# A change to a kernel

A Trainium2 kernel in raw Bass. Each change is traced through the code before it is run; then its result is given, and at the end why.

## The inputs

From the reference program:

~~~python
kernel_name = 'mk_prb_d1_jaxref_r8_0b5f7f'
~~~

The reference program's inputs, by name, type and shape:

~~~text
L0_attn_x: float32 [16, 256, 128]
L0_attn_Wqkv: float32 [128, 384]
L0_attn_bqkv: float32 [384]
L0_attn_Wout: float32 [128, 128]
L0_attn_bout: float32 [128]
L0_attn_omega: float32 [2, 16, 8, 32]
L0_attn_quad_nodes: float32 [2]
L0_attn_quad_weights: float32 [2]
L0_ffn_gamma_x: float32 [128]
L0_ffn_gamma_slot: float32 [128]
L0_ffn_slot_embeds: float32 [8, 64, 128]
L0_ffn_w1: float32 [128, 512]
L0_ffn_w2: float32 [512, 128]
~~~

## The kernel

This version passes the check below. Parts that the changes do not touch are left out, as marked.

~~~python
from contextlib import ExitStack
import concourse.bass as bass
from concourse import mybir
F32 = mybir.dt.float32
F32R = mybir.dt.float32r
F16 = mybir.dt.float16
BF16 = mybir.dt.bfloat16
ALU = mybir.AluOpType
ACT = mybir.ActivationFunctionType
AX_X = mybir.AxisListType.X
B, T, C = 16, 256, 128
# ... lines 12 to 19 stand in the diff
HID = 512
# ... lines 21 to 23 left out
DEN_FLOOR = 1e-6
CLIP = 20.0
LN_EXP = "natural_log_exp_and_others"
def count(b, per, extra):
    i, u = b
    if isinstance(i, int):
        return (2 * i + u) * per + extra
    return i * (2 * per) + (u * per + extra)
# ... lines 32 to 34 left out
def after(eng, sem, value):
    if isinstance(value, int) and value <= 0:
        return
    eng.wait_ge(sem, value)
def hold(eng, sem, value):
    if isinstance(value, int) and value <= 0:
# ... lines 41 to 46 stand in the diff
    return (i + u // 2, u % 2)
# ... lines 48 to 55 left out
def build(nc, x, Wqkv, bqkv, Wout, bout, omega, nodes, weights, gamma_x, gamma_slot, slot_embeds,
          w1, w2, out):
    with ExitStack() as ctx:
        def sb(name, shape, dt=F32):
            return ctx.enter_context(nc.sbuf_tensor(name, shape, dt))
        def pb(name, shape):
            return ctx.enter_context(nc.psum_tensor(name, shape, F32))
        def sem(name):
            return ctx.enter_context(nc.semaphore(name))
# ... lines 65 to 71 stand in the diff
        w1_f = sb("w1_f", [128, HID])
# ... lines 73 to 79 stand in the diff
        gs_bc = sb("gs_bc", [128, 128])
# ... lines 81 to 86 left out
        node_c = sb("node_c", [128, 1])
# ... lines 88 to 93 left out
        coef_pos = sb("coef_pos", [128, 1])
        coef_ln = sb("coef_ln", [128, 1])
        f_bias = sb("f_bias", [128, 1])
        f_low = sb("f_low", [128, 1])
        f_high = sb("f_high", [128, 1])
# ... lines 99 to 110 left out
        qkv = sb("qkv", [128, TILES, 384])
        qk_sq = sb("qk_sq", [128, TILES, 256])
# ... lines 113 to 133 stand in the diff
        slot_rs = sb("slot_rs", [128, 2, 2])
# ... lines 135 to 139 left out
        comb_rs = sb("comb_rs", [128, TILES])
# ... lines 141 to 149 stand in the diff
        x3h = x23[:, 1, :].bitcast(F16)
# ... lines 151 to 156 left out
        d_late = sem("d_late")
# ... lines 158 to 161 left out
        pool_id = sem("pool_id")
        vz_const = sem("vz_const")
# ... lines 164 to 168 left out
        f_root = sem("f_root")
        f_pos = sem("f_pos")
        f_ln = sem("f_ln")
        f_ok = sem("f_ok")
        om_s = sem("om_s")
        se_ss = sem("se_ss")
        se_cl = sem("se_cl")
        se_a = sem("se_a")
# ... lines 177 to 197 left out
        red_ok = sem("red_ok")
# ... lines 199 to 206 stand in the diff
        stq_ok = sem("stq_ok")
        stk_ok = sem("stk_ok")
# ... lines 209 to 227 stand in the diff
        shd_ok = sem("shd_ok")
# ... lines 229 to 238 left out
        ge_ok = sem("ge_ok")
        pr_ok = sem("pr_ok")
        prs_ok = sem("prs_ok")
        fi_ok = sem("fi_ok")
        rf_ok = sem("rf_ok")
        o1_ok = sem("o1_ok")
        o2_ok = sem("o2_ok")
        VE, VL, VY, VT, SS, SM, SL, SY, ST_, NQ, NM, NL, NY, NT, CS, CT_ = range(16)
        block = ctx.enter_context(nc.Block())
        @block.sync
        def _(sp):
# ... lines 250 to 269 left out
            for hl in range(4):
                for r in range(R):
# ... lines 272 to 274 left out
                    sp.dma_start(dst, src).then_inc(d_om, 16)
            load_x((0, 1), T, 0, 0)
            spread(gs_bc, gamma_slot, C).then_inc(d_se, 16)
            sp.dma_start(se_rows[:, :, :], slot_embeds.rearrange("(c p) d -> p c d", p=128)).then_inc(d_se, 16)
# ... lines 279 to 291 stand in the diff
                    store((0, 0), 0, 1)
            with sp.Fori(1, B // 2 - 1) as i:
# ... lines 294 to 300 left out
            for b in range(B - 3, B):
# ... lines 302 to 308 stand in the diff
            pool.memset(ident[:, :], 1.0).then_inc(pool_id, 1)
            pool.memset(causal[:, :], 1.0).then_inc(pool_id, 1)
# ... lines 311 to 331 stand in the diff
                hold(pool, d_x[b[1]], landed(b, 1))
                hold(pool, o1_ok, count(b, 1, -1))
                pool.tensor_tensor(xres[:, b[1], :, :], xin[:, b[1], :, :],
                                   bout_bc[:, :].rearrange("p (a c) -> p a c", a=1).broadcast_to([128, TILES, C]),
                                   ALU.add).then_inc(xr_ok, 1)
# ... lines 337 to 363 stand in the diff
                pool.tensor_tensor(qk_n[:, :, :].rearrange("p j (h d) -> p j h d", d=HD),
                                   qkv[:, :, 0:256].rearrange("p j (h d) -> p j h d", d=HD), rn,
                                   ALU.mult).then_inc(qkn_ok, 1)
            def stack_low(b):
                hold(pool, sthi_ok, count(b, 1, 1))
# ... lines 369 to 387 stand in the diff
                    if s == 2 and nxt:
                        squares(b1)
                    if s == 4 and nxt:
# ... lines 391 to 403 stand in the diff
            def ln_exp(src, log, y, w, done, got):
                nc.scalar.activation(small[:, log, 0:w], small[:, src, 0:w], ACT.Ln).then_inc(done, 1)
                after(act, done, got)
                nc.scalar.activation(small[:, y, 0:w], small[:, log, 0:w], ACT.Exp, scale=-0.5).then_inc(done, 1)
# ... lines 408 to 410 left out
            def sum_squares(b):
                after(act, xn_ok, count(b, 1, 1))
                for j in range(TILES):
                    last = nc.scalar.activation(junk[:, j, :], xn[:, j, :], ACT.Square,
                                                accum_out=small[:, SS, j:j + 1])
                last.then_inc(ss_ok, 1)
# ... lines 417 to 425 left out
            def stack_high(b):
                after(act, qkn_ok, count(b, 1, 1))
                after(act, stt_ok, count(b, 2, 0))
                for q in (0, 2):
                    last = nc.scalar.activation(stack[:, :, q, :],
                                                qk_n[:, :, :].rearrange("p j (h d) -> p (j h) d", d=32), ACT.Copy)
                last.then_inc(sthi_ok, 1)
            def k_stack(b):
                after(act, stt_ok, count(b, 2, 2))
# ... lines 435 to 458 stand in the diff
            def combine_exp(b):
                after(act, shc_ok, count(b, 1, 1))
                nc.scalar.activation(comb_t[:, :, :], x23[:, :, :], ACT.Exp).then_inc(ec_ok, 1)
# ... lines 462 to 499 left out
            nc.scalar.activation(small[:, CT_, 8:12], small[:, CT_, 4:8], ACT.Exp, scale=-0.5).then_inc(se_a, 1)
            sum_squares(b1)
            k_stack(b0)
            rms_root(b1)
# ... lines 504 to 548 stand in the diff
                        rms_root(b2)
                    if s == 7 and nxt:
                        gelu(b)
                        nc.scalar.preload_act_table_set(LN_EXP)
# ... lines 553 to 559 stand in the diff
                ys, ts = small[:, y, 0:w], small[:, t, 0:w]
                nc.vector.scalar_tensor_tensor(ts, ys, -0.5, ys, ALU.mult, ALU.mult).then_inc(done, 1)
# ... lines 562 to 566 left out
            def ln_stats(b):
                after(dve, d_x[b[1]], landed(b, 1))
                for j in range(TILES):
                    last = nc.vector.bn_stats(bn6[:, j, :], xin[:, b[1], j, :])
                last.then_inc(ln_s, 1)
                hold(dve, ln_s, count(b, 3, 1))
                for j in range(TILES):
                    last = nc.vector.bn_aggr(mv[:, j, :], bn6[:, j, :])
                last.then_inc(ln_s, 1)
                after(dve, ln_s, count(b, 3, 2))
                nc.vector.tensor_scalar(small[:, VE, 0:2], mv[:, :, 1], LN_EPS, None, ALU.add).then_inc(ln_s, 1)
            def ln_apply(b):
                after(dve, ln_a, count(b, 2, 2))
                after(dve, ln_s, count(b, 3, 3))
                newton(VE, VY, VT, 2, ln_n, b, 3)
                after(dve, tr_ok, count(b, 1, 0))
                for j in range(TILES):
                    last = nc.vector.tensor_scalar(xn[:, j, :], xin[:, b[1], j, :], mv[:, j, 0:1],
                                                   small[:, VT, j:j + 1], ALU.subtract, ALU.mult)
                last.then_inc(xn_ok, 1)
# ... lines 587 to 590 left out
            def rms_apply(b):
                after(dve, rms_a, count(b, 2, 2))
                after(dve, ss_cl, count(b, 1, 1))
                newton(SM, SY, ST_, 2, rms_n, b, 3)
                after(dve, sl_ok, count(b, 1, -1))
                for j in range(TILES):
                    last = nc.vector.scalar_tensor_tensor(xg[:, b[1], j, 0:C], xn[:, j, :], small[:, ST_, j:j + 1],
                                                          gx_rt[:, :], ALU.mult, ALU.mult)
                last.then_inc(xg_ok, 1)
            def xt_low(b):
                after(dve, xth_ok, count(b, 1, 1))
# ... lines 602 to 608 stand in the diff
                    last = nc.vector.tensor_tensor(qkv[:, j, :], x01[:, j, 0:384], bqkv_bc[:, :], ALU.add)
                last.then_inc(qkvs_ok, 1)
# ... lines 611 to 620 left out
                newton(NM, NY, NT, 64, qk_nw, b, 3)
# ... lines 622 to 668 stand in the diff
# ... lines 669 to 684 left out
            def add_experts(b):
# ... lines 686 to 690 left out
                for j in range(TILES):
                    last = nc.vector.scalar_tensor_tensor(ffn_res[:, j, :], v[:, j, 0:C], comb_rs[:, j:j + 1],
                                                          xres[:, b[1], j, :], ALU.mult, ALU.add)
                last.then_inc(o1_ok, 1)
            def add_attention(b):
                after(dve, wo_ok, count(b, 1, 1))
# ... lines 697 to 703 stand in the diff
            dve.wait_ge(d_rows, 32)
            nc.vector.tensor_scalar(gx_rt[:, :], gx_bc[:, :], float(C) ** 0.5, None, ALU.mult).then_inc(gx_s, 1)
# ... lines 706 to 712 left out
            nc.vector.tensor_tensor(wqkv_lo[:, :], wqkv_f[:, :], wqkv_hi[:, :].bitcast(F32),
                                    ALU.subtract).then_inc(wq_split, 1)
            xt_low(b0)
            dve.wait_ge(d_feat, 16 * 5)
            nc.vector.tensor_scalar(node_b2[:, :], node_b[:, :], 0.0, 2.0, ALU.max, ALU.mult)
            nc.vector.tensor_scalar(weight_pos[:, :], weight_c[:, :], 0.0, 1.0 / M, ALU.max, ALU.mult).then_inc(f_in, 1)
            nc.vector.tensor_scalar(f_low[:, :], node_c[:, :], -CLIP, None, ALU.add)
            nc.vector.tensor_scalar(f_high[:, :], node_c[:, :], CLIP, None, ALU.add)
            qkv_bias(b0)
            dve.wait_ge(f_root, 1)
            nc.vector.tensor_scalar(coef_pos[:, :], coef[:, :], 1e-30, None, ALU.max).then_inc(f_pos, 1)
            dve.wait_ge(d_om, 16 * 8)
            for r in range(R):
                v = omega_f[:, :, :].rearrange("p a (h r m) -> p (a h) r m", h=2, r=R)[:, :, r, :]
                last = nc.vector.tensor_scalar(v, v, om_scale[:, r:r + 1], None, ALU.mult)
# ... lines 728 to 735 left out
            nc.vector.tensor_tensor(omega_st[64:96, :, :], omega_f[:, :, :], omega_st[0:32, :, :],
                                    ALU.subtract).then_inc(om_s, 1)
            dve.wait_ge(f_ln, 1)
            nc.vector.tensor_tensor(f_bias[:, :], coef_ln[:, :], node_c[:, :], ALU.subtract).then_inc(f_ok, 1)
            dve.wait_ge(d_se, 32)
            nc.vector.tensor_scalar(gs_rt[:, :], gs_bc[:, :], float(C) ** 0.5, None, ALU.mult).then_inc(gs_s, 1)
            dve.wait_ge(se_ss, 1)
            nc.vector.tensor_scalar(small[:, CT_, 0:4], small[:, CS, 0:4], NORM_FLOOR, None, ALU.max).then_inc(se_cl, 1)
            ln_apply(b1)
# ... lines 745 to 753 left out
            for c in range(NCH):
                last = nc.vector.scalar_tensor_tensor(se_n[:, c, :], se_rows[:, c, :], small[:, CT_, 12 + c:13 + c],
                                                      gs_rt[:, :], ALU.mult, ALU.mult)
# ... lines 757 to 763 stand in the diff
# ... lines 764 to 766 left out
            nc.vector.tensor_tensor(w1_lo[:, :], w1_f[:, :], w1_hi[:, :].bitcast(F32), ALU.subtract).then_inc(w1_split, 1)
            def row(b, first, nxt, nxt2):
# ... lines 769 to 784 stand in the diff
                        slots_low(b)
                        if nxt:
                            q_stack(b1)
# ... lines 788 to 828 stand in the diff
        def _(pe):
            def three(dst, a_hi, a_lo, w_hi, w_lo, start, stop):
                for i, (a, w) in enumerate(((a_hi, w_hi), (a_hi, w_lo), (a_lo, w_hi))):
                    mm = nc.tensor.matmul(dst, a, w, start=start and i == 0, stop=stop and i == 2,
                                          skip_group_check=True)
                return mm
            def transposes(b):
# ... lines 836 to 840 left out
                for j in range(TILES):
                    mm = nc.tensor.transpose(x01[:, 0, 256 + 128 * j:384 + 128 * j], xg[:, b[1], j, 0:C],
                                             ident[:, :])
                mm.then_inc(tr_ok, 1)
# ... lines 845 to 850 stand in the diff
                          True, True).then_inc(qkv_ok, 1)
            def stacks(b):
# ... lines 853 to 855 left out
                for k, bank in enumerate((x2h, x3h)):
                    for g in range(4):
                        for j in range(TILES):
                            mm = nc.tensor.transpose(bank[0:96, 256 * g + 128 * j:256 * g + 128 * j + 128],
                                                     stack[:, 8 * j + 4 * k + g, :, :].rearrange("p a d -> p (a d)"),
                                                     ident16[:, :])
                    mm.then_inc(stt_ok, 1)
            def project(b, p):
                after(pe, stq_ok, count(b, 1, 1))
                after(pe, stk_ok, count(b, 1, 1))
                after(pe, cl_ok, count(b, 8, p))
                g = p // 2
                for k in range(2):
                    mm = nc.tensor.matmul(p_feat[:, T * k:T * k + T], omega_st[:, p, :],
                                          stack_t[:, b[1], k, T * g:T * g + T], start=True, stop=True)
# ... lines 871 to 929 stand in the diff
                               c % 2 == 0, False)
                mm.then_inc(lg_ok, 1)
# ... lines 932 to 981 left out
            def combine(b):
                after(pe, prs_ok, count(b, 1, 1))
                after(pe, ec_ok, count(b, 1, 1))
                for j in range(TILES):
                    for c in range(NCH):
                        mm = nc.tensor.matmul(x23[:, 0, 129 * j:129 * j + 129], comb_t[:, c, 128 * j:128 * j + 128],
                                              proc[:, c, :], start=(c == 0), stop=(c == NCH - 1),
                                              skip_group_check=True)
                mm.then_inc(fi_ok, 1)
# ... lines 991 to 1006 left out
            def row(b, first, nxt, nxt2):
                b1, bp = step(b, 1), step(b, -1)
                for s in range(8):
                    scores(b, s)
                    if s == 0:
                        if not first:
                            context(bp, 7)
                        if nxt:
# ... lines 1015 to 1031 stand in the diff
                            pe.wait_ge(d_late, 16 * LATE)
# ... lines 1033 to 1048 left out
            run_rows(pe, row)
# ... lines 1050 to 1056 stand in the diff
        'L0_ffn_slot_embeds', 'L0_ffn_w1', 'L0_ffn_w2']
# ... lines 1058 to 1075 left out
~~~

## The check

Each version is built for the chip and then run in the instruction-level simulator with its race detector on. The run must end, and the outputs must be finite and agree with the reference within bounds. A version can fail by a data race, a semaphore race, a deadlock, NaN or inf, wrong values, a read of memory that it has not written, or a refusal by the build. The simulator fills memory that was never written with NaN and refuses most reads of bytes that still belong to an earlier tile.

## Change 1, to the kernel above

~~~diff
--- before.py
+++ after.py
@@ -12,8 +12,8 @@
 HEADS, HD = 16, 8
 R, M = 2, 32
 PAIRS = HEADS // 2
-GROUPS = 4
-GP = PAIRS // GROUPS
+QUADS = 4
+FULL = 6
 TILES = T // 128
 SLOTS = 512
 NCH = SLOTS // 128
@@ -41,6 +41,8 @@
         return
     eng.wait_ge(sem, value)
     eng.nop(nofuse=True)
+def v_col(a):
+    return (HD + 1) * (a % 3)
 def step(b, k):
     i, u = b
     u += k
@@ -65,7 +67,7 @@
         ident = sb("ident", [128, 128])
         ident16 = sb("ident16", [128, 128], F16)
         neg_ident = sb("neg_ident", [128, 128], BF16)
-        causal = sb("causal", [128, 128])
+        causal = sb("causal", [128, 384])
         wqkv_f = sb("wqkv_f", [128, 384])
         wqkv_hi = sb("wqkv_hi", [128, 384], F32R)
         wqkv_lo = sb("wqkv_lo", [128, 384], F32R)
@@ -73,7 +75,7 @@
         w1_hi = sb("w1_hi", [128, HID], F32R)
         w1_lo = sb("w1_lo", [128, HID], F32R)
         w2_sb = sb("w2_sb", [128, MCH, 128])
-        wout_sb = sb("wout_sb", [128, 2, 128])
+        wout_sb = sb("wout_sb", [128, 128])
         bqkv_bc = sb("bqkv_bc", [128, 384])
         bout_bc = sb("bout_bc", [128, 128])
         gx_bc = sb("gx_bc", [128, 128])
@@ -113,21 +115,15 @@
         qk_n = sb("qk_n", [128, TILES, 256])
         stack = sb("stack", [128, 16, 3, 32], F16)
         stack_t = sb("stack_t", [96, 2, 2, 1024], F16)
-        vw_all = sb("vw_all", [128, 16, GP, 128], F32R)
-        vw_hi = sb("vw_hi", [128, 16, GP, 128], F32R)
-        kf = sb("kf", [128, 4, T])
-        qf = sb("qf", [128, 4, 2, T])
-        arg = sb("arg", [128, 2, 512])
-        s_mask = sb("s_mask", [128, 2, 4, 128])
-        sd_hi = sb("sd_hi", [128, 2, 4, 128], F32R)
-        sd_lo = sb("sd_lo", [128, 2, 4, 128], F32R)
-        so_hi = sb("so_hi", [128, 2, 2, 128], F32R)
-        so_lo = sb("so_lo", [128, 2, 2, 128], F32R)
-        ctx_sb = sb("ctx_sb", [128, 512])
-        num = sb("num", [128, 2, T])
-        den = sb("den", [128, 2, T])
-        rden = sb("rden", [128, 2, T])
-        attn_t = sb("attn_t", [128, 2, T])
+        vw = sb("vw", [128, 2, TILES, HEADS, 32])
+        feat = sb("feat", [128, 4, 2 * T])
+        arg = sb("arg", [128, 2, 2 * T])
+        s_sb = sb("s_sb", [128, 2, 2, 384])
+        ctx_sb = sb("ctx_sb", [128, 2, T])
+        den = sb("den", [128, TILES, HEADS])
+        rden = sb("rden", [128, TILES, HEADS])
+        attn = sb("attn", [128, TILES, C])
+        attn_t = sb("attn_t", [128, T])
         maxima = sb("maxima", [128, 6], BF16)
         disp = sb("disp", [128, TILES, SLOTS])
         comb_t = sb("comb_t", [128, NCH, T])
@@ -141,9 +137,9 @@
         ffn_res = sb("ffn_res", [128, TILES, C])
         out_sb = sb("out_sb", [128, 2, TILES, C])
         p_feat = pb("p_feat", [128, 512])
-        p_diag = pb("p_diag", [128, 4, 128])
-        p_off = pb("p_off", [128, 512])
-        p_ctx = pb("p_ctx", [128, 2, 2, 128])
+        p_sa = pb("p_sa", [128, 512])
+        p_sb = pb("p_sb", [128, 512])
+        p_ctx = pb("p_ctx", [128, 2, T])
         x01 = pb("x01", [128, 2, 512])
         x23 = pb("x23", [128, 2, 512])
         x2h = x23[:, 0, :].bitcast(F16)
@@ -199,8 +195,7 @@
         qk_a = sem("qk_a")
         qk_nw = sem("qk_nw")
         qkn_ok = sem("qkn_ok")
-        vh_ok = sem("vh_ok")
-        vl_ok = sem("vl_ok")
+        v_ok = sem("v_ok")
         sthi_ok = sem("sthi_ok")
         stlo_ok = sem("stlo_ok")
         stt_ok = sem("stt_ok")
@@ -209,19 +204,19 @@
         ft_ok = sem("ft_ok")
         cl_ok = sem("cl_ok")
         fe_ok = sem("fe_ok")
-        scd_ok = sem("scd_ok")
-        sco_ok = sem("sco_ok")
-        sm_ok = sem("sm_ok")
-        sdh_ok = sem("sdh_ok")
-        sdl_ok = sem("sdl_ok")
-        sdl7_ok = sem("sdl7_ok")
-        soh_ok = sem("soh_ok")
-        sol_ok = sem("sol_ok")
+        sa_ok = sem("sa_ok")
+        sb_ok = sem("sb_ok")
+        ea_ok = sem("ea_ok")
+        eb_ok = sem("eb_ok")
+        mb_ok = sem("mb_ok")
         cx_ok = sem("cx_ok")
         cs_ok = sem("cs_ok")
-        nd_ok = sem("nd_ok")
+        ct_ok = sem("ct_ok")
+        dn_ok = sem("dn_ok")
         rd_ok = sem("rd_ok")
         at_ok = sem("at_ok")
+        ab_ok = sem("ab_ok")
+        as_ok = sem("as_ok")
         wo_ok = sem("wo_ok")
         lg_ok = sem("lg_ok")
         mx_ok = sem("mx_ok")
@@ -279,13 +274,7 @@
             sp.dma_start(w1_f[:, :], w1).then_inc(d_w1, 16)
             spread(bout_bc, bout, C).then_inc(d_bo, 16)
             sp.dma_start(w2_sb[:, :, :], w2.rearrange("(c p) d -> p c d", p=128)).then_inc(d_late, 16)
-            wv = Wout.rearrange("(a g q u d) n -> a g u q d n", a=2, g=2, q=GP, u=2)
-            for half in range(2):
-                for g in range(2):
-                    for u in range(2):
-                        for hl in range(2):
-                            a = 64 * g + 32 * u + 16 * hl
-                            sp.dma_start(wout_sb[a:a + 16, half, :], wv[half, g, u]).then_inc(d_late, 16)
+            sp.dma_start(wout_sb[:, :], Wout).then_inc(d_late, 16)
             for u in range(2):
                 load_x((1, u), (2 + u) * T, 1 + u, 1 + u)
                 if u:
@@ -302,7 +291,7 @@
                 store((0, b % 2), b * T, b + 1)
             for u in range(2):
                 sp.wait_ge(d_out[u], 8 * B)
-        LATE = 1 + 16
+        LATE = 2
         @block.gpsimd
         def _(pool):
             pool.memset(omega_f[:, :, :], 0.0).then_inc(om_zero, 1)
@@ -311,21 +300,20 @@
             pool.wait_ge(pool_id, 2)
             pool.affine_select(out=ident[:, :], in_=ident[:, :], compare_op=ALU.is_equal, fill=0.0, base=0,
                                pattern=[[-1, 128]], channel_multiplier=1).then_inc(pool_id, 1)
-            pool.affine_select(out=causal[:, :], in_=causal[:, :], compare_op=ALU.is_ge, fill=0.0, base=0,
-                               pattern=[[1, 128]], channel_multiplier=-1).then_inc(pool_id, 1)
+            pool.affine_select(out=causal[:, 0:128], in_=causal[:, 0:128], compare_op=ALU.is_ge, fill=0.0, base=0,
+                               pattern=[[1, 128]], channel_multiplier=-1)
+            pool.affine_select(out=causal[:, 256:384], in_=causal[:, 256:384], compare_op=ALU.is_ge, fill=0.0,
+                               base=0, pattern=[[1, 128]], channel_multiplier=-1).then_inc(pool_id, 1)
             pool.wait_ge(pool_id, 4)
             pool.tensor_copy(ident16[:, :], ident[:, :])
             pool.tensor_scalar(neg_ident[:, :], ident[:, :], -1.0, None, ALU.mult).then_inc(pool_id, 1)
-            pool.memset(qf[:, :, :, :], 0.0)
             pool.memset(xg[:, :, :, C:C + 1], 1.0)
             pool.memset(proc[:, :, C:C + 1], 1.0)
-            pool.memset(vw_all[:, :, :, :].bitcast(F32), 0.0)
-            pool.memset(vw_hi[:, :, :, :].bitcast(F32), 0.0).then_inc(vz_const, 1)
+            pool.memset(vw[:, :, :, :, :], 0.0).then_inc(vz_const, 1)
             pool.wait_ge(vz_const, 1)
-            for vw in (vw_all, vw_hi):
-                for q in range(GP):
-                    v = vw[:, :, q, 64:128].bitcast(F32).rearrange("p a (h c) -> p a h c", c=16)
-                    last = pool.memset(v[:, :, :, 8 * q:8 * q + 8], 1.0)
+            for a in range(4):
+                one = v_col(a) + HD
+                last = pool.memset(vw[:, :, :, QUADS * a:QUADS * a + QUADS, one:one + 1], 1.0)
             last.then_inc(vz_const, 1)
             pool.wait_ge(vz_const, 2)
             def residual(b):
@@ -337,27 +325,15 @@
             def squares(b):
                 hold(pool, qkvs_ok, count(b, 1, 1))
                 pool.tensor_tensor(qk_sq[:, :, :], qkv[:, :, 0:256], qkv[:, :, 0:256], ALU.mult).then_inc(sq_ok, 1)
-            def placed(vw, b, j, q, col):
-                a = 8 * b[1] + 4 * j
-                v = vw[:, a:a + 4, q, :].rearrange("p g (u c) -> p g u c", c=32)
-                return v[:, :, 0:2, col + 8 * q:col + 8 * q + 8]
-            def v_of(j, q):
-                return qkv[:, j, 256:384].rearrange("p (g q u d) -> p g q u d", g=GROUPS, q=GP, u=2)[:, :, q]
-            def place_v_high(b):
+            def place_v(b):
                 hold(pool, qkvs_ok, count(b, 1, 1))
                 hold(pool, cx_ok, count(b, 8, -8))
-                for vw in (vw_all, vw_hi):
-                    for j in range(TILES):
-                        for q in range(GP):
-                            last = pool.tensor_copy(placed(vw, b, j, q, 0), v_of(j, q))
-                last.then_inc(vh_ok, 1)
-            def place_v_low(b):
-                hold(pool, vh_ok, count(b, 1, 1))
-                for j in range(TILES):
-                    for q in range(GP):
-                        last = pool.tensor_tensor(placed(vw_all, b, j, q, 16), v_of(j, q),
-                                                  placed(vw_all, b, j, q, 0).bitcast(F32), ALU.subtract)
-                last.then_inc(vl_ok, 1)
+                for a in range(4):
+                    heads = slice(QUADS * a, QUADS * a + QUADS)
+                    c = 256 + 32 * a
+                    last = pool.tensor_copy(vw[:, b[1], :, heads, v_col(a):v_col(a) + HD],
+                                            qkv[:, :, c:c + 32].rearrange("p j (h d) -> p j h d", d=HD))
+                last.then_inc(v_ok, 1)
             def qk_apply(b):
                 hold(pool, qk_nw, count(b, 3, 3))
                 rn = small[:, NT, :].rearrange("p (j h a) -> p j h a", j=2, a=1).broadcast_to([128, 2, 32, HD])
@@ -369,19 +345,17 @@
                 hold(pool, qkn_ok, count(b, 1, 1))
                 pool.tensor_tensor(stack[:, :, 1, :], qk_n[:, :, :].rearrange("p j (h d) -> p (j h) d", d=32),
                                    stack[:, :, 0, :], ALU.subtract).then_inc(stlo_ok, 1)
-            def diag_low(b, p):
-                hold(pool, sdh_ok, count(b, 8, p + 1))
-                hold(pool, sm_ok, count(b, 8, p + 1))
-                hold(pool, cx_ok, count(b, 8, p - 1))
-                pool.tensor_tensor(sd_lo[:, p % 2, :, :], s_mask[:, p % 2, :, :],
-                                   sd_hi[:, p % 2, :, :].bitcast(F32), ALU.subtract).then_inc(sdl_ok, 1)
+            def mask_b(b, p):
+                hold(pool, eb_ok, count(b, 8, p + 1))
+                v = s_sb[:, p % 2, 1, :].rearrange("p (a t) -> p a t", t=128)[:, 0:3:2, :]
+                m = causal[:, 0:128].rearrange("p (a t) -> p a t", a=1).broadcast_to([128, 2, 128])
+                pool.tensor_tensor(v, v, m, ALU.mult).then_inc(mb_ok, 1)
             pool.wait_ge(d_bo, 16)
             residual((0, 0))
             squares((0, 0))
             qk_apply((0, 0))
             stack_low((0, 0))
-            place_v_high((0, 0))
-            place_v_low((0, 0))
+            place_v((0, 0))
             def row(b, first, nxt, nxt2):
                 b1 = step(b, 1)
                 for s in range(8):
@@ -391,13 +365,10 @@
                         qk_apply(b1)
                     if s == 5 and nxt:
                         stack_low(b1)
-                    if s < 7:
-                        diag_low(b, s)
+                    mask_b(b, s)
                     if s == 2 and nxt:
                         residual(b1)
-                        place_v_high(b1)
-                    if s == 5 and nxt:
-                        place_v_low(b1)
+                        place_v(b1)
             run_rows(pool, row)
         @block.scalar
         def _(act):
@@ -435,24 +406,20 @@
                 nc.scalar.activation(stack_t[:, b[1], 1, :], x3h[0:96, :], ACT.Copy).then_inc(stk_ok, 1)
             def feature_exp(b, p):
                 after(act, cl_ok, count(b, 8, p + 1))
-                after(act, scd_ok, count(b, 8, p - 3))
-                nc.scalar.activation(kf[:, p % 4, :], arg[:, p % 2, T:2 * T], ACT.Exp, bias=f_bias[:, 0:1])
-                for h in range(2):
-                    a = slice(64 * h, 64 * h + 64)
-                    last = nc.scalar.activation(qf[a, p % 4, h, :], arg[a, p % 2, 0:T], ACT.Exp, bias=f_bias[a, 0:1])
-                last.then_inc(fe_ok, 1)
-            def off_high(b, p):
-                after(act, sco_ok, count(b, 8, p + 1))
+                after(act, sb_ok, count(b, 8, p - 3))
+                nc.scalar.activation(feat[:, p % 4, :], arg[:, p % 2, :], ACT.Exp, bias=f_bias[:, 0:1]).then_inc(fe_ok, 1)
+            def evac_b(b, p):
+                after(act, sb_ok, count(b, 8, p + 1))
                 after(act, cx_ok, count(b, 8, p - 1))
-                nc.scalar.activation(so_hi[:, p % 2, :, :], p_off[:, 0:256], ACT.Copy).then_inc(soh_ok, 1)
-            def diag_high(b, p):
-                after(act, sm_ok, count(b, 8, p + 1))
-                after(act, cx_ok, count(b, 8, p - 1))
-                nc.scalar.activation(sd_hi[:, p % 2, :, :], s_mask[:, p % 2, :, :], ACT.Copy).then_inc(sdh_ok, 1)
+                nc.scalar.activation(s_sb[:, p % 2, 1, :], p_sb[:, 0:384], ACT.Copy).then_inc(eb_ok, 1)
             def ctx_copy(b, g):
-                after(act, cx_ok, count(b, 8, GP * g + GP))
-                after(act, nd_ok, count(b, GROUPS, g))
-                nc.scalar.activation(ctx_sb[:, :], p_ctx[:, :, :, :], ACT.Copy).then_inc(cs_ok, 1)
+                after(act, cx_ok, count(b, 8, (FULL, PAIRS)[g]))
+                after(act, ct_ok, count(b, 1, 0))
+                nc.scalar.activation(ctx_sb[:, g, :], p_ctx[:, g, :], ACT.Copy).then_inc(cs_ok, 1)
+            def attn_copy(b):
+                after(act, ab_ok, count(b, 1, 1))
+                after(act, wo_ok, count(b, 1, 0))
+                nc.scalar.activation(attn_t[:, :], x23[:, 1, 0:T], ACT.Copy).then_inc(as_ok, 1)
             def dispatch_exp(b):
                 after(act, shd_ok, count(b, 1, 1))
                 nc.scalar.activation(disp[:, :, :], x01[:, :, :], ACT.Exp).then_inc(ed_ok, 1)
@@ -504,45 +471,42 @@
             act.wait_ge(se_t, 1)
             nc.scalar.activation(se_hi[:, :], x01[:, 0, :], ACT.Copy).then_inc(se_h, 1)
             act.wait_ge(f_ok, 1)
-            act.wait_ge(vz_const, 1)
             feature_exp(b0, 0)
             def row(b, first, nxt, nxt2):
                 b1, b2, bp = step(b, 1), step(b, 2), step(b, -1)
                 for s in range(8):
                     if s == 1 and not first:
                         proc_copy(bp)
+                    if s == 2 and not first:
+                        attn_copy(bp)
                     if s == 4:
                         dispatch_exp(b)
-                    if s == 3:
+                    if s == 7:
                         ctx_copy(b, 0)
-                    if s == 7:
-                        ctx_copy(b, 2)
                     if s == 6:
                         slots_high(b)
                         if nxt:
                             k_stack(b1)
                     if s == 7 and not nxt:
                         gelu(b)
-                    off_high(b, s)
-                    if s == 6 and nxt2:
-                        sum_squares(b2)
                     if s < 7:
                         feature_exp(b, s + 1)
                     elif nxt:
                         feature_exp(b1, 0)
+                    evac_b(b, s)
+                    if s == 6 and nxt2:
+                        sum_squares(b2)
                     if s == 0:
                         if not first:
-                            ctx_copy(bp, 3)
+                            ctx_copy(bp, 1)
                         if nxt:
                             xt_high(b1)
-                    diag_high(b, s)
                     if s == 2 and nxt:
                         qk_root(b1)
                     if s == 4:
                         if nxt:
                             stack_high(b1)
                         combine_exp(b)
-                        ctx_copy(b, 1)
                         if nxt2:
                             ln_root(b2)
                     if s == 6 and nxt2:
@@ -553,7 +517,8 @@
             run_rows(act, row)
             last_row = (B // 2 - 1, 1)
             proc_copy(last_row)
-            ctx_copy(last_row, 3)
+            ctx_copy(last_row, 1)
+            attn_copy(last_row)
         @block.vector
         def _(dve):
             def newton(src, y, t, w, done, base, extra):
@@ -602,7 +567,7 @@
                 nc.vector.tensor_tensor(xt_lo[:, b[1], :], x01[:, 0, :], xt_hi[:, b[1], :].bitcast(F32),
                                         ALU.subtract).then_inc(xtl_ok, 1)
             def qkv_bias(b):
-                after(dve, vl_ok, count(b, 1, 0))
+                after(dve, v_ok, count(b, 1, 0))
                 after(dve, qkn_ok, count(b, 1, 0))
                 for j in range(TILES):
                     after(dve, qkv_ok, count(b, 2, j + 1))
@@ -622,47 +587,35 @@
             def q_stack(b):
                 after(dve, stt_ok, count(b, 2, 1))
                 nc.vector.tensor_copy(stack_t[:, b[1], 0, :], x2h[0:96, :]).then_inc(stq_ok, 1)
-            def clip_arg(b, p):
+            def clip(b, p):
                 after(dve, ft_ok, count(b, 8, p + 1))
                 after(dve, fe_ok, count(b, 8, p - 1))
                 nc.vector.tensor_scalar(arg[:, p % 2, :], p_feat[:, :], f_low[:, 0:1], f_high[:, 0:1], ALU.max,
                                         ALU.min).then_inc(cl_ok, 1)
-            def mask(b, p):
-                after(dve, scd_ok, count(b, 8, p + 1))
-                if p == 1:
-                    after(dve, sdl7_ok, count(b, 1, 0))
-                else:
-                    after(dve, sdl_ok, count(b, 7, p - 1))
-                nc.vector.tensor_tensor(s_mask[:, p % 2, :, :], p_diag[:, :, :],
-                                        causal[:, :].rearrange("p (a t) -> p a t", a=1).broadcast_to([128, 4, 128]),
-                                        ALU.mult).then_inc(sm_ok, 1)
-            def last_diag_low(b):
-                after(dve, sdh_ok, count(b, 8, 8))
-                after(dve, sm_ok, count(b, 8, 8))
-                after(dve, cx_ok, count(b, 8, 6))
-                nc.vector.tensor_tensor(sd_lo[:, 1, :, :], s_mask[:, 1, :, :], sd_hi[:, 1, :, :].bitcast(F32),
-                                        ALU.subtract).then_inc(sdl7_ok, 1)
-            def off_low(b, p):
-                after(dve, soh_ok, count(b, 8, p + 1))
+            def evac_a(b, p):
+                after(dve, sa_ok, count(b, 8, p + 1))
                 after(dve, cx_ok, count(b, 8, p - 1))
-                nc.vector.tensor_tensor(so_lo[:, p % 2, :, :], p_off[:, 0:256],
-                                        so_hi[:, p % 2, :, :].bitcast(F32), ALU.subtract).then_inc(sol_ok, 1)
-            def ctx_gather(b, g):
-                after(dve, cs_ok, count(b, GROUPS, g + 1))
-                after(dve, at_ok, count(b, 2, g // 2 - 1))
-                for u in range(2):
-                    a, h = 64 * (g % 2) + 32 * u, slice(T * u, T * u + T)
-                    nc.vector.tensor_copy(num[a:a + 32, g // 2, :], ctx_sb[32 * u:32 * u + 32, h])
-                    last = nc.vector.tensor_scalar(den[a:a + 32, g // 2, :], ctx_sb[64 + 32 * u:96 + 32 * u, h],
-                                                   DEN_FLOOR, None, ALU.max)
-                last.then_inc(nd_ok, 1)
-            def ctx_norm(b, half):
-                after(dve, nd_ok, count(b, GROUPS, 2 * half + 2))
-                nc.vector.reciprocal(rden[:, half, :], den[:, half, :]).then_inc(rd_ok, 1)
-                after(dve, rd_ok, count(b, 2, half + 1))
-                after(dve, wo_ok, count(b, 1, 0))
-                nc.vector.tensor_tensor(attn_t[:, half, :], num[:, half, :], rden[:, half, :],
-                                        ALU.mult).then_inc(at_ok, 1)
+                nc.vector.tensor_tensor(s_sb[:, p % 2, 0, :], p_sa[:, 0:384], causal[:, :], ALU.mult).then_inc(ea_ok, 1)
+            def ctx_norm(b):
+                after(dve, ct_ok, count(b, 1, 1))
+                t = x01[:, 1, :].rearrange("p (g j q r) -> p g j q r", g=2, j=TILES, q=QUADS)
+                for j in range(TILES):
+                    last = nc.vector.tensor_scalar(
+                        den[:, j, 0:12].rearrange("p (a q) -> p q a", q=QUADS),
+                        t[:, 0, j, :, HD:HD + 19:9], DEN_FLOOR, None, ALU.max)
+                nc.vector.tensor_scalar(den[:, :, 12:16], t[:, 1, :, :, HD], DEN_FLOOR, None,
+                                        ALU.max).then_inc(dn_ok, 1)
+                after(dve, dn_ok, count(b, 1, 1))
+                nc.vector.reciprocal(rden[:, :, :], den[:, :, :]).then_inc(rd_ok, 1)
+                after(dve, rd_ok, count(b, 1, 1))
+                after(dve, ab_ok, count(b, 1, 0))
+                for a in range(4):
+                    rows = t[:, a // 3, :, :, v_col(a):v_col(a) + HD]
+                    rn = rden[:, :, QUADS * a:QUADS * a + QUADS].rearrange("p j (q d) -> p j q d", d=1).broadcast_to(
+                        [128, TILES, QUADS, HD])
+                    last = nc.vector.tensor_tensor(
+                        attn[:, :, 32 * a:32 * a + 32].rearrange("p j (q d) -> p j q d", d=HD), rows, rn, ALU.mult)
+                last.then_inc(at_ok, 1)
             def token_maxima(b):
                 after(dve, lg_ok, count(b, 2, 1))
                 nc.vector.tensor_reduce(maxima[:, 4:6], x01[:, :, :], AX_X, ALU.max)
@@ -697,7 +650,7 @@
                 after(dve, o1_ok, count(b, 1, 1))
                 after(dve, d_out[b[1]], landed(b, 0))
                 nc.vector.tensor_tensor(out_sb[:, b[1], :, :],
-                                        x23[:, 1, 0:256].rearrange("p (j c) -> p j c", j=2), ffn_res[:, :, :],
+                                        x23[:, 1, 256:512].rearrange("p (j c) -> p j c", j=2), ffn_res[:, :, :],
                                         ALU.add).then_inc(o2_ok, 1)
             b0, b1 = (0, 0), (0, 1)
             ln_stats(b0)
@@ -757,7 +710,7 @@
             last.then_inc(se_ok, 1)
             q_stack(b0)
             ss_floor(b1)
-            clip_arg(b0, 0)
+            clip(b0, 0)
             dve.wait_ge(se_h, 1)
             nc.vector.tensor_tensor(se_lo[:, :], x01[:, 0, :], se_hi[:, :].bitcast(F32), ALU.subtract).then_inc(se_l, 1)
             rms_apply(b1)
@@ -769,16 +722,15 @@
                 b1, b2, bp = step(b, 1), step(b, 2), step(b, -1)
                 for s in range(8):
                     if s == 1:
-                        if not first:
-                            ctx_gather(bp, 3)
                         if nxt:
                             xt_low(b1)
+                        if not first:
+                            ctx_norm(bp)
                     if s == 2:
                         if nxt:
                             qkv_bias(b1)
                         if not first:
                             add_experts(bp)
-                            add_attention(bp)
                     if s == 5:
                         slots_norm(b)
                     if s == 6:
@@ -788,41 +740,29 @@
                     if s == 3:
                         token_maxima(b)
                     if s < 7:
-                        clip_arg(b, s + 1)
+                        clip(b, s + 1)
                     elif nxt:
-                        clip_arg(b1, 0)
+                        clip(b1, 0)
                     if s == 3:
                         slot_maxima(b)
-                    if s == 0 and not first:
-                        ctx_norm(bp, 0)
-                    off_low(b, s)
-                    mask(b, s)
-                    if s == 1 and not first:
-                        ctx_norm(bp, 1)
+                    evac_a(b, s)
+                    if s == 2 and not first:
+                        add_attention(bp)
                     if s == 2 and nxt:
                         qk_norms(b1)
                     if s == 3 and nxt:
                         qk_newton(b1)
-                    if s == 4:
-                        ctx_gather(b, 0)
-                        if nxt2:
-                            ln_stats(b2)
-                    if s == 5:
-                        ctx_gather(b, 1)
-                        if nxt2:
-                            ln_apply(b2)
+                    if s == 4 and nxt2:
+                        ln_stats(b2)
+                    if s == 5 and nxt2:
+                        ln_apply(b2)
                     if s == 6 and nxt2:
                         ss_floor(b2)
-                    if s == 7:
-                        last_diag_low(b)
-                        if nxt2:
-                            rms_apply(b2)
-                        ctx_gather(b, 2)
+                    if s == 7 and nxt2:
+                        rms_apply(b2)
             run_rows(dve, row)
             last_row = (B // 2 - 1, 1)
-            ctx_norm(last_row, 0)
-            ctx_gather(last_row, 3)
-            ctx_norm(last_row, 1)
+            ctx_norm(last_row)
             add_experts(last_row)
             add_attention(last_row)
         @block.tensor
@@ -845,6 +785,7 @@
             def qkv_product(b):
                 after(pe, xtl_ok, count(b, 1, 1))
                 after(pe, xth_ok, count(b, 1, 1))
+                after(pe, at_ok, count(b, 1, -1))
                 for j in range(TILES):
                     sl = slice(128 * j, 128 * j + 128)
                     three(x01[:, j, 0:384], xt_hi[:, b[1], sl], xt_lo[:, b[1], sl], wqkv_hi[:, :], wqkv_lo[:, :],
@@ -871,59 +812,65 @@
                 mm.then_inc(ft_ok, 1)
             def scores(b, p):
                 after(pe, fe_ok, count(b, 8, p + 1))
-                after(pe, sm_ok, count(b, 8, p))
-                after(pe, soh_ok, count(b, 8, p))
-                after(pe, sol_ok, count(b, 8, p))
-                q, k = qf[:, p % 4, :, :], kf[:, p % 4, :]
-                nc.tensor.matmul(p_off[:, 0:256], k[:, 0:128], q[:, :, 128:256], start=True,
-                                 stop=True).then_inc(sco_ok, 1)
-                nc.tensor.matmul(p_diag[:, 0:2, :], k[:, 0:128], q[:, :, 0:128], start=True, stop=True)
-                nc.tensor.matmul(p_diag[:, 2:4, :], k[:, 128:256], q[:, :, 128:256], start=True,
-                                 stop=True).then_inc(scd_ok, 1)
+                after(pe, ea_ok, count(b, 8, p))
+                after(pe, eb_ok, count(b, 8, p))
+                for kt in range(TILES):
+                    for u, (bank, done) in enumerate(((p_sa, sa_ok), (p_sb, sb_ok))):
+                        f = feat[64 * u:64 * u + 64, p % 4, :]
+                        mm = nc.tensor.matmul(bank[:, T * kt:T * kt + T - 128 * kt],
+                                              f[:, T + 128 * kt:T + 128 * kt + 128], f[:, 128 * kt:T],
+                                              start=True, stop=True, skip_group_check=True)
+                        if kt == 1:
+                            mm.then_inc(done, 1)
             def context(b, p):
-                g, q, x = p // GP, p % GP, p % 2
-                after(pe, sdh_ok, count(b, 8, p + 1))
-                if p < 7:
-                    after(pe, sdl_ok, count(b, 7, p + 1))
-                else:
-                    after(pe, sdl7_ok, count(b, 1, 1))
-                after(pe, soh_ok, count(b, 8, p + 1))
-                after(pe, sol_ok, count(b, 8, p + 1))
-                after(pe, vh_ok, count(b, 1, 1))
-                after(pe, vl_ok, count(b, 1, 1))
-                if q == 0:
-                    after(pe, cs_ok, count(b, GROUPS, g))
-                t0, t1 = 8 * b[1] + g, 8 * b[1] + 4 + g
-                lo, hi = p_ctx[:, :, 0, :], p_ctx[:, :, 1, :]
-                products = ((lo, t0, sd_hi[:, x, 0:2, :], sd_lo[:, x, 0:2, :]),
-                            (hi, t0, so_hi[:, x, :, :], so_lo[:, x, :, :]),
-                            (hi, t1, sd_hi[:, x, 2:4, :], sd_lo[:, x, 2:4, :]))
-                for i, (dst, t, s_hi, s_lo) in enumerate(products):
-                    nc.tensor.matmul(dst, vw_all[:, t, q, :], s_hi, start=(q == 0 and i == 0), stop=False,
-                                     skip_group_check=True)
-                    mm = nc.tensor.matmul(dst, vw_hi[:, t, q, :], s_lo, start=False, stop=(q == GP - 1 and i != 1),
-                                          skip_group_check=True)
+                after(pe, ea_ok, count(b, 8, p + 1))
+                after(pe, mb_ok, count(b, 8, p + 1))
+                after(pe, v_ok, count(b, 1, 1))
+                if p == 0:
+                    after(pe, cs_ok, count(b, 2, 0))
+                if p == FULL:
+                    after(pe, cs_ok, count(b, 2, 1))
+                a = p // 2
+                for kt in range(TILES):
+                    for u in range(2):
+                        q = 2 * (p % 2) + u
+                        mm = nc.tensor.matmul(p_ctx[32 * q:32 * q + 32, p // FULL, 128 * kt:T],
+                                              vw[:, b[1], kt, QUADS * a + q, :],
+                                              s_sb[:, p % 2, u, T * kt:T * kt + T - 128 * kt],
+                                              start=(kt == 0 and a % 3 == 0), stop=(kt == 1 and a in (2, 3)),
+                                              skip_group_check=True)
                 mm.then_inc(cx_ok, 1)
+            def ctx_transposed(b):
+                after(pe, cs_ok, count(b, 2, 2))
+                after(pe, ge_ok, count(b, 2, 1))
+                for g in range(2):
+                    for j in range(TILES):
+                        o = 256 * g + 128 * j
+                        mm = nc.tensor.transpose(x01[:, 1, o:o + 128], ctx_sb[:, g, 128 * j:128 * j + 128], ident[:, :])
+                mm.then_inc(ct_ok, 1)
+            def attn_back(b):
+                after(pe, at_ok, count(b, 1, 1))
+                after(pe, prs_ok, count(b, 1, 1))
+                for j in range(TILES):
+                    mm = nc.tensor.transpose(x23[:, 1, 128 * j:128 * j + 128], attn[:, j, :], ident[:, :])
+                mm.then_inc(ab_ok, 1)
             def attention_out(b):
-                after(pe, prs_ok, count(b, 1, 1))
-                for half in range(2):
-                    after(pe, at_ok, count(b, 2, half + 1))
-                    for j in range(TILES):
-                        mm = nc.tensor.matmul(x23[:, 1, 128 * j:128 * j + 128],
-                                              attn_t[:, half, 128 * j:128 * j + 128], wout_sb[:, half, :],
-                                              start=(half == 0 and j == 0), stop=(half == 1), skip_group_check=True)
+                after(pe, as_ok, count(b, 1, 1))
+                for j in range(TILES):
+                    mm = nc.tensor.matmul(x23[:, 1, 256 + 128 * j:384 + 128 * j], attn_t[:, 128 * j:128 * j + 128],
+                                          wout_sb[:, :], start=True, stop=True, skip_group_check=True)
                 mm.then_inc(wo_ok, 1)
             def logits(b, nxt):
                 if nxt:
                     after(pe, qkvs_ok, count(b, 1, 2))
                 after(pe, ge_ok, count(b, 2, 0))
-                after(pe, o1_ok, count(b, 1, 0))
-                after(pe, o2_ok, count(b, 1, 0))
                 hi, lo = xt_hi[:, b[1], 256:512], xt_lo[:, b[1], 256:512]
                 for j in range(TILES):
                     sl = slice(128 * j, 128 * j + 128)
                     mm = three(x01[:, j, :], hi[:, sl], lo[:, sl], se_hi[:, :], se_lo[:, :], True, False)
                 mm.then_inc(lg_ok, 1)
+                after(pe, o1_ok, count(b, 1, 0))
+                after(pe, o2_ok, count(b, 1, 0))
                 for c in range(NCH):
                     sl = slice(128 * c, 128 * c + 128)
                     mm = three(x23[:, c // 2, T * (c % 2):T * (c % 2) + T], se_hi[:, sl], se_lo[:, sl], hi, lo,
@@ -1015,17 +962,20 @@
                             transposes(b1)
                         if not first:
                             processed(bp)
-                    if s == 1:
-                        if nxt:
-                            qkv_product(b1)
-                        if not first:
-                            combine(bp)
+                            ctx_transposed(bp)
+                    if s == 1 and not first:
+                        combine(bp)
+                    if s == 2 and not first:
+                        attention_out(bp)
                     if s == 4:
                         slot_sums(b)
                     if s > 0:
                         context(b, s - 1)
-                    if s == 1 and not first:
-                        attention_out(bp)
+                    if s == 1:
+                        if not first:
+                            attn_back(bp)
+                        if nxt:
+                            qkv_product(b1)
                     if s == 2:
                         if first:
                             pe.wait_ge(w1_split, 2)
@@ -1050,7 +1000,9 @@
             last_row = (B // 2 - 1, 1)
             processed(last_row)
             context(last_row, 7)
+            ctx_transposed(last_row)
             combine(last_row)
+            attn_back(last_row)
             attention_out(last_row)
 _INS = ['L0_attn_x', 'L0_attn_Wqkv', 'L0_attn_bqkv', 'L0_attn_Wout', 'L0_attn_bout', 'L0_attn_omega',
         'L0_attn_quad_nodes', 'L0_attn_quad_weights', 'L0_ffn_gamma_x', 'L0_ffn_gamma_slot',
~~~

### Trace

1. The hunks in order:
 - Constants: QUADS=4, FULL=6; `v_col(a)` gives 0, 9, 18, 0.
 - Buffers: causal grows to 384 columns; wout_sb is one [128,128]. vw, feat, s_sb, ctx_sb, den, attn and attn_t replace the hi/lo sets.
 - PSUM: p_sa, p_sb and p_ctx [128,2,T] replace p_diag, p_off and the old p_ctx.
 - Semaphores: v, sa, sb, ea, eb, mb, ct, dn, ab and as come in; the sd/so/sm/nd family goes.
 - SP: Wout in one DMA, LATE=2.
 - Pool: two causal selects, vw setup, place_v, mask_b.
 - ACT: feature_exp, evac_b, ctx_copy, attn_copy, new order.
 - DVE: evac_a, ctx_norm, output columns 256:512.
 - PE: scores, context, ctx_transposed, attn_back, attention_out; `qkv_product` gains an at_ok wait; logits moves its o1/o2 waits.

2. PSUM space. p_feat, p_sa, p_sb and p_ctx take 2 KiB each (p_ctx: 2·256·4 = 2048 bytes). x01 and x23 take two banks each, so eight in all. SBUF shrinks, by the removed vw pair among others.

3. Setup. pool_id: two memsets give 2, the ident select 3, the second causal select 4; `wait_ge(pool_id, 4)` matches. Columns 128:256 stay 1. The score layout is kt=0 at 0:256 (diagonal, then full) and kt=1 at 256:384 (diagonal), so the mask fits. vw is zeroed (vz_const 1), then the ones go to columns 8, 17, 26, 8 (vz_const 2). The dropped `act.wait_ge(vz_const, 1)` guarded the qf zeros; feat is written whole by the Exp, so nothing needs it. The late load is w2 plus Wout, two increments, equal to LATE.

4. Head mapping. Context uses a=p//2, q=2(p%2)+u, head 4a+q = 2p+u. place_v copies qkv columns 256+32a as four heads of 8. attn columns are 32a+8q+d, which is natural order, so plain Wout fits.

5. Scores. For u=0 the rows are 0:64 into p_sa; for u=1 they are 64:128 into p_sb. Do two row tiles share a bank? No, each has its own; the Trainium skill's PSUM page says different row tiles cannot access the same bank at the same time. Rewriting the banks waits on `ea_ok` and `eb_ok` count p. feat slot p%4 is rewritten after `sb_ok` p-3, that is, after scores p-4.

6. Context flags. p=0 starts quadrants 0 and 1, p=1 starts 2 and 3; kt=1 then accumulates on 128:256. For a=1 and 2 start is False and the zero columns of vw add nothing to other heads. At p=6 and 7 start clears the bits of the bank in each quadrant; does this spoil group 0? Its sums are finished and only bits are cleared, as the PSUM page of the Trainium skill says. The bank is shared, though: ACT copies group 0 while PE could write group 1. `if p == FULL: after(pe, cs_ok, count(b, 2, 1))` orders them, and p=0 waits for both copies of the previous row.

7. s_sb. evac_a and evac_b wait for cx_ok p-1, so the slot's user p-2 is done. mask_b holds eb_ok p+1 and multiplies blocks 0 and 2 in place; context waits ea_ok and mb_ok. vw half b[1]: `hold(pool, cx_ok, count(b, 8, -8))` covers the row two back.

8. ctx_norm shapes. Transposes put 256g+128j+32q+r in x01 bank 1. `HD:HD + 19:9` is 8, 17, 26, three entries, matching den as [128,4,3]. Group 1 gives [128,2,4] for heads 12 to 15. The multiply has [128,2,4,8] on all operands, one from PSUM. dn_ok, rd_ok and ab_ok order the stages.

9. x01 bank 1. ctx_transposed waits only `ge_ok` 1 of 2; gelu and processed are left out, and processed precedes it on PE. The next writer, qkv_product(b1), waits at_ok count(b1,1,-1), which is the rows through bp. On the last row without qkv_product, attn_back waits the same at_ok before logits. Logits' x01 half lost the o1/o2 waits, but those guard x23, and they still stand before its x23 half.

10. x23 bank 1. attn_back writes 0:256 after prs_ok and at_ok; ACT copies; attention_out waits as_ok and writes 256:512; add_attention reads those after wo_ok. The ACT read and the PE write are ordered. attn_t is rewritten after wo_ok of the previous row, and ctx_sb after ct_ok.

11. Is there a cycle at s=0? PE's ctx_transposed(bp) needs ctx_copy(bp,1), which on ACT follows feature_exp(b,1) and evac_b(b,0). feature_exp(b,1) needs clip(b,1), hence project(b,1). The project call is in left-out lines after context. If it ran one step ahead, at the end of step 0, the ring would close; two steps ahead leaves it open. The printed order puts clip(b,s+1) before evac_a(b,s), and k_stack(b1) and q_stack(b1) early in s=6, which fits two steps ahead. The call itself cannot be read, so no cycle is shown.

12. Middle steps under that reading. s=1: ctx_norm(bp) has ct_ok from s=0 and feeds attn_back and qkv_product. s=2: attn_copy leads ACT, attention_out follows, and add_attention comes after clip(b,3) and evac_a(b,2). Logits' o2 wait then resolves, as scores(b,2) is already issued. Pool's squares(b1) waits qkvs_ok from DVE s=2; context(b,1) needs only mask_b(b,1). s=7: ctx_copy(b,0) has cx_ok 6 from context(b,5) in s=6, before context(b,6) asks for it. The tails on PE, ACT and DVE match in order.

13. Weighing. No printed line shows a fault. The riskiest new access is the group 0 copy from the bank that group 1 shares, closed by the `p == FULL` wait. The residual risk is a deadlock through the unseen place of project. The forecast is a pass.

Verdict before the run: it passes the check (chance of passing: 77 in 100).

### Result

The version passed the check. It also gave the right result on a Trainium2 chip.

## Why change 1 passed

A near version produced NaN or inf:

~~~text
NonfiniteError: dt.float32@p_feat_set:[[512, 128], [1, 512]]_acted has 286 nonfinite elements, 0.4364013671875%
~~~

From that version to this one (the hunks that bear on the fault; 6 others are left out):

~~~diff
--- before.py
+++ after.py
@@ -407,7 +406,7 @@
                 nc.scalar.activation(stack_t[:, b[1], 1, :], x3h[0:96, :], ACT.Copy).then_inc(stk_ok, 1)
             def feature_exp(b, p):
-                after(act, ft_ok, count(b, 8, p + 1))
+                after(act, cl_ok, count(b, 8, p + 1))
                 after(act, sb_ok, count(b, 8, p - 3))
-                nc.scalar.activation(feat[:, p % 4, :], p_feat[:, :], ACT.Exp, bias=f_bias[:, 0:1]).then_inc(fe_ok, 1)
+                nc.scalar.activation(feat[:, p % 4, :], arg[:, p % 2, :], ACT.Exp, bias=f_bias[:, 0:1]).then_inc(fe_ok, 1)
             def evac_b(b, p):
                 after(act, sb_ok, count(b, 8, p + 1))
@@ -590,7 +589,8 @@
                 nc.vector.tensor_copy(stack_t[:, b[1], 0, :], x2h[0:96, :]).then_inc(stq_ok, 1)
             def clip(b, p):
-                after(dve, fe_ok, count(b, 8, p + 1))
-                f = feat[:, p % 4, :]
-                nc.vector.tensor_scalar(f, f, f_low[:, 0:1], f_high[:, 0:1], ALU.max, ALU.min).then_inc(cl_ok, 1)
+                after(dve, ft_ok, count(b, 8, p + 1))
+                after(dve, fe_ok, count(b, 8, p - 1))
+                nc.vector.tensor_scalar(arg[:, p % 2, :], p_feat[:, :], f_low[:, 0:1], f_high[:, 0:1], ALU.max,
+                                        ALU.min).then_inc(cl_ok, 1)
             def evac_a(b, p):
                 after(dve, sa_ok, count(b, 8, p + 1))
@@ -670,4 +670,6 @@
             nc.vector.tensor_scalar(node_b2[:, :], node_b[:, :], 0.0, 2.0, ALU.max, ALU.mult)
             nc.vector.tensor_scalar(weight_pos[:, :], weight_c[:, :], 0.0, 1.0 / M, ALU.max, ALU.mult).then_inc(f_in, 1)
+            nc.vector.tensor_scalar(f_low[:, :], node_c[:, :], -CLIP, None, ALU.add)
+            nc.vector.tensor_scalar(f_high[:, :], node_c[:, :], CLIP, None, ALU.add)
             qkv_bias(b0)
             dve.wait_ge(f_root, 1)
@@ -689,7 +691,4 @@
             dve.wait_ge(f_ln, 1)
             nc.vector.tensor_tensor(f_bias[:, :], coef_ln[:, :], node_c[:, :], ALU.subtract).then_inc(f_ok, 1)
-            dve.wait_ge(f_pos, 1)
-            nc.vector.tensor_scalar(f_low[:, :], coef_pos[:, :], math.exp(-CLIP), None, ALU.mult)
-            nc.vector.tensor_scalar(f_high[:, :], coef_pos[:, :], math.exp(CLIP), None, ALU.mult).then_inc(f_clip, 1)
             dve.wait_ge(d_se, 32)
             nc.vector.tensor_scalar(gs_rt[:, :], gs_bc[:, :], float(C) ** 0.5, None, ALU.mult).then_inc(gs_s, 1)
~~~

The place most easily broken is the merged Exp that now writes keys and queries together: `nc.scalar.activation(feat[:, p % 4, :], arg[:, p % 2, :], ACT.Exp, bias=f_bias[:, 0:1])`. The line that keeps it finite is `clip`, which bounds `p_feat` between `f_low` and `f_high` before the Exp. The bounds are `node_c` minus and plus `CLIP` (20) and the bias is `coef_ln` minus `node_c`, so the exponent stays within 20 of `coef_ln`. `after(act, cl_ok, count(b, 8, p + 1))` orders the two.

The near version ran Exp straight on `p_feat[:, :]` and bounded `feat` afterwards with `coef_pos` times `math.exp(-CLIP)` and `math.exp(CLIP)`. For finite values the two orders agree up to rounding. The message names the set `p_feat` with `_acted`, 128 by 512: 286 of 65,536 elements is 0.4364 percent. The activation result was therefore refused before the later bound could matter. Overflow is the likely kind, though the message prints no value. The rule, that a nonfinite activation result fails, comes from the stated check and the message. No run of the near version on a chip is shown.

For the new shared bank, `if p == FULL: after(pe, cs_ok, count(b, 2, 1))` orders the group 0 copy before group 1 is written.

The trace in hindsight. The forecast was right. Step 6 closed the shared `p_ctx` bank. The trace never tested the range entering the Exp, the place the near version failed.

Step 9's "waits only `ge_ok` 1 of 2" holds for the `ge_ok` count but is not the full list: `ctx_transposed` also waits `cs_ok`, count(b, 2, 2), which step 11 uses.

Step 12 is false in "context(b,1) needs only mask_b(b,1)": `context` also waits `ea_ok` (p + 1) and `v_ok`.

Steps 11 and 12 rested on the left-out `project` call and on the place of `logits`. The passing run settles that no cycle closes there; it does not prove the "two steps ahead" reading.

To carry over. When a change merges or moves an Exp, check that its input is bounded before the instruction, since a clip of the result comes too late for a checker that refuses nonfinite intermediates.
